# A change to a kernel

A Trainium2 kernel in Tile for eight cores. Each change is traced through the code before it is run; then its result is given, and at the end why.

## The inputs

From the reference program:

~~~python
kernel_name = 'mk_adaln_ffn_d2_seqx_r8_296993'
~~~

The reference program's inputs, by name, type and shape, before any split over the cores:

~~~text
x: bfloat16 [32, 32, 512]
cond_128: bfloat16 [32, 128]
fside_S_0: bfloat16 [32]
L0_cond_weight: bfloat16 [32, 8, 9]
L0_cond_c_weight: bfloat16 [32, 128]
L0_ffn_w_gate: bfloat16 [8, 170, 64]
L0_ffn_w_up: bfloat16 [8, 170, 64]
L0_ffn_w_down: bfloat16 [8, 64, 170]
L1_cond_W0: bfloat16 [128, 128]
L1_cond_b0: bfloat16 [128]
L1_cond_W1: bfloat16 [128, 128]
L1_cond_b1: bfloat16 [128]
L1_cond_W2: bfloat16 [128, 8]
L1_cond_b2: bfloat16 [8]
L1_cond_weight: bfloat16 [8, 32, 32, 1]
L1_cond_bias_k: bfloat16 [8, 32]
L1_ffn_gate_w: bfloat16 [32, 512]
L1_ffn_expert_w: bfloat16 [32, 512, 512]
L1_ffn_expert_b: bfloat16 [32, 512]
~~~

## The kernel

This version passes the check below. Lines that stand in the diff are not repeated here, as marked.

~~~python
import numpy as np
import ml_dtypes
from concourse import bass, mybir
F32 = mybir.dt.float32
BF = mybir.dt.bfloat16
U32 = mybir.dt.uint32
AF = mybir.ActivationFunctionType
ALU = mybir.AluOpType
AX = mybir.AxisListType
GROUPS = [list(range(8))]
CAP = 32
# ... lines 12 to 20 stand in the diff
    tr = [(1, 2, 3), (1, 4, 5), (1, 7, 6), (2, 4, 6), (2, 5, 7), (3, 4, 7), (3, 6, 5)]
    s = np.zeros((8, 8), np.float32)
    s[0, :] = 1.0
    for i in range(1, 8):
        s[i, i] = 1.0
        s[i, 0] = -1.0
    for a, b, c in tr:
        for p, q, r in ((a, b, c), (b, c, a), (c, a, b)):
            s[q, r] = 1.0
            s[p, r] = -1.0
    return s
S = _signs()
def _variants():
    out = []
    for a in range(4):
        pats, idx = [], []
        for k in range(8):
            p = (S[2 * a, k], S[2 * a + 1, k])
            if p not in pats:
                pats.append(p)
            idx.append(pats.index(p))
# ... lines 42 to 465 stand in the diff
~~~

## The check

Each version is built for the chip and then run in the instruction-level simulator with its race detector on. The run must end, and the outputs must be finite and agree with the reference within bounds. A version can fail by a data race, a semaphore race, a deadlock, NaN or inf, wrong values, a read of memory that it has not written, or a refusal by the build. The simulator fills memory that was never written with NaN and refuses most reads of bytes that still belong to an earlier tile. Tile gives a tile its slot at its first write; tiles of one tag take their slots in the order in which the code first writes them, while other ready work may be reordered; a deadlock over slots is found when the kernel is built. The race detector takes semaphore waits and drains, with what follows from them, as order. Queue order serves between TensorE's matmuls and transposes, except in the row-tile case below; on another engine it does not order a compute instruction's write after an earlier compute instruction's read, whatever the distance. It also counts as data races, when nothing orders them, two engines on one PSUM bank and 32-partition quadrant, reads included; two matmuls from different row tiles of one tiling mode into one bank and quadrant; and two Pool instructions in which different Q7 cores both read or both write the same 16 partitions, the cores being counted from each operand's start partition. A wait on an engine's compute instruction covers its earlier compute instructions. Most reads of SBUF or PSUM bytes last written under another tensor's name are refused, padding included.

## Change 1, to the kernel above

~~~diff
--- before.py
+++ after.py
@@ -12,9 +12,13 @@
 NW = 8 * 170 * 64
 def input_shard_spec():
     ax = ("core_a", "core_b", "hbm")
+    pair = ("core_a", "core_b")
     return {
         "x": (ax, None, None),
         "cond_128": (ax, None),
+        "L0_ffn_w_gate": (pair, "hbm", None),
+        "L0_ffn_w_up": (pair, "hbm", None),
+        "L0_ffn_w_down": (pair, None, "hbm"),
         "L1_ffn_expert_w": (ax, None, None),
     }
 def _signs():
@@ -42,424 +46,528 @@
         out.append((pats, idx))
     return out
 VAR = _variants()
+_COLS = {}
 def _consts():
     p = np.arange(128)
-    ident = np.eye(128)
-    m8 = (p[:, None] // 8 == p[None, :] // 8).astype(np.float32)
-    m32 = (p[:, None] // 32 == np.arange(4)[None, :]).astype(np.float32)
-    tri = (p[:, None] <= p[None, :]).astype(np.float32)
     sg = np.zeros((128, 16))
     for a in range(4):
         for v, (s0, s1) in enumerate(VAR[a][0]):
             sg[:64, a * 4 + v] = s0
             sg[64:, a * 4 + v] = s1
-    io = np.broadcast_to(np.arange(1, 33)[None, :], (128, 32))
-    ones = np.ones((128, 128))
-    return np.concatenate([ident, m8, m32, tri, sg, io, ones], 1).astype(ml_dtypes.bfloat16)
+    parts = {
+        "m8": p[:, None] // 8 == p[None, :] // 8,
+        "rep8": (p[:, None] == p[None, :] % 8),
+        "ident": np.eye(128),
+        "ones": np.ones((128, 128)),
+        "m32": p[:, None] // 32 == np.arange(4)[None, :],
+        "sgn": sg,
+        "pm": np.broadcast_to(np.array([1.0, -1.0, 1.0, -1.0])[None, :], (128, 4)),
+        "io0": np.broadcast_to(np.arange(0, 32)[None, :], (128, 32)),
+        "io1": np.broadcast_to(np.arange(1, 33)[None, :], (128, 32)),
+        "tri": p[:, None] <= p[None, :],
+    }
+    at, cols = 0, []
+    for name, v in parts.items():
+        v = np.asarray(v, np.float32)
+        _COLS[name] = (at, at + v.shape[1])
+        at += v.shape[1]
+        cols.append(v)
+    return np.concatenate(cols, 1).astype(ml_dtypes.bfloat16)
+def _down_blocks(i, kap):
+    j0 = i & 1
+    want = [(j0, S[i, 2 * kap]), (1 - j0, S[i, 2 * kap + 1])]
+    have = [(0, 1), (1, 1), (0, -1), (1, -1), (0, 1), (1, 1), (0, -1)]
+    for f in range(7):
+        for l in range(f + 1, 7):
+            if have[f] == want[0] and have[l] == want[1]:
+                return f, l + 1, l - f
+    raise AssertionError
 def kernel(tc, ins, outs):
     nc = tc.nc
     out = outs[0]
     V, A, G, T, SY = nc.vector, nc.scalar, nc.gpsimd, nc.tensor, nc.sync
+    ET = mybir.EngineType
     cn = _consts()
     NCN = cn.shape[1]
     table = nc.inline_tensor(cn, name="consts")
     with tc.sbuf_pool(name="sb", bufs=1) as sb, tc.psum_pool(name="ps", bufs=8) as ps:
         def pt(shape=(128, 512), dt=F32):
             return ps.tile(list(shape), dt, name="pt", tag="pt")
-        C = sb.tile([128, NCN], BF, name="C")
-        ident = C[:, 0:128]
-        m8 = C[:, 128:256]
-        m32 = C[:, 256:260]
-        tri = C[:, 260:388]
-        sgn = C[:, 388:404]
-        iot = C[:, 404:436]
-        ones = C[:, 436:564]
-        onesf = sb.tile([128, 128], F32, name="onesf")
-        V.memset(onesf[:], 1.0)
-        xp = sb.tile([128, 520], BF, name="xp")
-        V.memset(xp[:, 0:4], 0.0)
-        V.memset(xp[:, 516:520], 0.0)
-        cw0 = sb.tile([32, 72], BF, name="cw0")
-        wg = sb.tile([85, 8, 2, 64], BF, name="wg")
-        wu = sb.tile([85, 8, 2, 64], BF, name="wu")
-        wd = sb.tile([128, 4, 170], BF, name="wd")
+        def ptb():
+            return pt((128, 1024), BF)
+        def st(shape, dt=BF, name=None):
+            return sb.tile(list(shape), dt, name=name)
+        C = st([128, NCN], name="C")
+        K = {n: C[:, a:b] for n, (a, b) in _COLS.items()}
+        ident, ones, iot0, iot1 = K["ident"], K["ones"], K["io0"], K["io1"]
+        wgu = st([85, 2, 2, 64], name="wgu")
+        wd = st([128, 85], name="wd")
+        xp = st([128, 520], name="xp")
+        wcv = st([8, 32, 9], name="wcv")
+        SY.dma_start(out=wgu[:, 0], in_=ins["L0_ffn_w_gate"].rearrange("j o d -> o j d"))
+        A.dma_start(out=wgu[:, 1], in_=ins["L0_ffn_w_up"].rearrange("j o d -> o j d"))
+        SY.dma_start(out=wd[:], in_=ins["L0_ffn_w_down"].rearrange("j d h -> (j d) h"))
+        A.dma_start(out=wcv[:], in_=ins["L0_cond_weight"].rearrange("o c t -> c o t"))
         SY.dma_start(out=C[:], in_=table[:, :])
-        SY.dma_start(out=cw0[:], in_=ins["L0_cond_weight"].rearrange("o c t -> o (c t)"))
-        SY.dma_start(out=xp[:, 4:516], in_=ins["x"].rearrange("n c l -> (n c) l"))
-        A.dma_start(out=wg[:], in_=ins["L0_ffn_w_gate"].rearrange("j (p q) d -> p j q d", q=2))
-        A.dma_start(out=wu[:], in_=ins["L0_ffn_w_up"].rearrange("j (p q) d -> p j q d", q=2))
-        A.dma_start(out=wd[:], in_=ins["L0_ffn_w_down"].rearrange("j d h -> (j d) h").rearrange("(c p) h -> p c h", p=128))
-        cd = sb.tile([4, 128], BF, name="cd")
-        ccw = sb.tile([32, 128], BF, name="ccw")
-        fs = sb.tile([1, 32], BF, name="fs")
-        W0 = sb.tile([128, 128], BF, name="W0")
-        W1 = sb.tile([128, 128], BF, name="W1")
-        W2 = sb.tile([128, 8], BF, name="W2")
-        b0 = sb.tile([128, 1], BF, name="b0")
-        b1 = sb.tile([128, 1], BF, name="b1")
-        b2 = sb.tile([1, 8], BF, name="b2")
-        wc = sb.tile([8, 32, 4, 32], BF, name="wc")
-        bk = sb.tile([8, 32], BF, name="bk")
-        gw = sb.tile([32, 512], BF, name="gw")
-        eb = sb.tile([32, 512], BF, name="eb")
+        A.dma_start(out=xp[:, 4:516], in_=ins["x"].rearrange("n c l -> (n c) l"))
+        cd = st([4, 128], name="cd")
+        ccw = st([32, 128], name="ccw")
+        fs = st([1, 32], name="fs")
+        W0 = st([128, 128], name="W0")
+        W1 = st([128, 128], name="W1")
+        W2 = st([128, 8], name="W2")
+        b0 = st([128, 1], name="b0")
+        b1 = st([128, 1], name="b1")
+        b2 = st([1, 8], name="b2")
+        wc = st([8, 32, 4, 32], name="wc")
+        bk = st([8, 32], name="bk")
+        gw = st([32, 512], name="gw")
+        eb = st([32, 512], name="eb")
         SY.dma_start(out=cd[:], in_=ins["cond_128"][:, :])
         SY.dma_start(out=ccw[:], in_=ins["L0_cond_c_weight"][:, :])
-        SY.dma_start(out=fs[:], in_=ins["fside_S_0"][:].unsqueeze(0))
         SY.dma_start(out=W0[:], in_=ins["L1_cond_W0"][:, :])
         SY.dma_start(out=b0[:], in_=ins["L1_cond_b0"][:].unsqueeze(1))
+        SY.dma_start(out=fs[:], in_=ins["fside_S_0"][:].unsqueeze(0))
         SY.dma_start(out=W1[:], in_=ins["L1_cond_W1"][:, :])
         SY.dma_start(out=b1[:], in_=ins["L1_cond_b1"][:].unsqueeze(1))
         SY.dma_start(out=W2[:], in_=ins["L1_cond_W2"][:, :])
         SY.dma_start(out=b2[:], in_=ins["L1_cond_b2"][:].unsqueeze(0))
+        SY.dma_start(out=bk[:], in_=ins["L1_cond_bias_k"][:, :])
         for n in range(4):
-            G.dma_start(out=wc[:, :, n, :], in_=ins["L1_cond_weight"].rearrange("k o i u -> k o (i u)"))
-        SY.dma_start(out=bk[:], in_=ins["L1_cond_bias_k"][:, :])
+            SY.dma_start(out=wc[:, :, n, :], in_=ins["L1_cond_weight"].rearrange("k o i u -> k o (i u)"))
         SY.dma_start(out=gw[:], in_=ins["L1_ffn_gate_w"][:, :])
+        ew = [st([128, 4, 512], name=f"ew{e}") for e in range(4)]
+        for e in range(4):
+            for hf in range(2):
+                SY.dma_start(
+                    out=ew[e][:, hf * 2 : hf * 2 + 2, :],
+                    in_=ins["L1_ffn_expert_w"][e, hf * 256 : (hf + 1) * 256, :].rearrange("(c p) d -> p c d", p=128),
+                )
         SY.dma_start(out=eb[:], in_=ins["L1_ffn_expert_b"][:, :])
-        ew = [sb.tile([128, 4, 512], BF, name=f"ew{e}") for e in range(4)]
-        for e in range(4):
-            SY.dma_start(out=ew[e][:], in_=ins["L1_ffn_expert_w"][e].rearrange("(c p) d -> p c d", p=128))
-        wt = sb.tile([128, 9, 128], BF, name="wt")
-        cw3 = cw0[:].rearrange("o (c t) -> o t c", t=9)
-        wrep = sb.tile([32, 9, 16, 8], BF, name="wrep")
-        V.tensor_copy(wrep[:, 0:5], cw3[:, 0:5].unsqueeze(2).to_broadcast([32, 5, 16, 8]))
-        G.tensor_copy(wrep[:, 5:9], cw3[:, 5:9].unsqueeze(2).to_broadcast([32, 4, 16, 8]))
-        for t0 in range(0, 9, 4):
-            n = min(4, 9 - t0)
-            p = pt()
-            for t in range(n):
-                T.matmul(
-                    p[:, t * 128 : (t + 1) * 128],
-                    lhsT=wrep[:, t0 + t].rearrange("o r c -> o (r c)"),
-                    rhs=ident[0:32, 0:32].unsqueeze(1).to_broadcast([32, 4, 32]),
-                    start=True,
-                    stop=True,
-                )
-            V.tensor_tensor(
-                wt[:, t0 : t0 + n, :],
-                p[:, 0 : n * 128].rearrange("p (t f) -> p t f", t=n),
-                m8.unsqueeze(1).to_broadcast([128, n, 128]),
-                ALU.mult,
-            )
-        p = pt((128, 1024), BF)
-        T.transpose(p[:, 0:4], cd[:], ident[0:4, 0:4])
-        T.transpose(p[:, 4:36], ccw[:], ident[0:32, 0:32])
-        cT = sb.tile([128, 36], BF, name="cT")
-        V.tensor_copy(cT[:], p[:, 0:36])
-        cr = sb.tile([128, 4, 32], BF, name="cr")
+        with tc.manual_schedule(engines={ET.PE, ET.Activation, ET.DVE}):
+            _body(tc, nc, ins, out, locals())
+def _body(tc, nc, ins, out, env):
+    V, A, G, T, SY = nc.vector, nc.scalar, nc.gpsimd, nc.tensor, nc.sync
+    sb, st, pt, ptb, K = env["sb"], env["st"], env["pt"], env["ptb"], env["K"]
+    ident, ones, iot0, iot1 = K["ident"], K["ones"], K["io0"], K["io1"]
+    wgu, wd, xp, wcv = env["wgu"], env["wd"], env["xp"], env["wcv"]
+    cd, ccw, fs, W0, W1, W2 = (env[n] for n in ("cd", "ccw", "fs", "W0", "W1", "W2"))
+    b0, b1, b2, wc, bk, gw, eb, ew = (env[n] for n in ("b0", "b1", "b2", "wc", "bk", "gw", "eb", "ew"))
+    onesf = st([128, 128], F32, name="onesf")
+    acc = st([128, 3], F32, name="acc")
+    V.memset(acc[:], 0.0)
+    V.memset(onesf[:], 1.0 / NW)
+    V.memset(xp[:, 0:4], 0.0)
+    V.memset(xp[:, 516:520], 0.0)
+    warm = st([128, 512], name="warm")
+    V.memset(warm[:], 0.0)
+    p = pt()
+    for _ in range(5):
+        T.matmul(p[:], lhsT=warm[:, 0:128], rhs=warm[:], start=True, stop=True)
+    V.tensor_reduce(acc[0:85, 0:2], wgu[:].rearrange("p m j d -> p m (j d)"), axis=AX.X, op=ALU.add, apply_absolute_value=True)
+    V.tensor_reduce(acc[:, 2:3], wd[:], axis=AX.X, op=ALU.add, apply_absolute_value=True)
+    accs = st([128, 8, 3], F32, name="accs")
+    with tc.collective(replica_groups=GROUPS, shared_outs=[accs[:]], sems=1) as cc:
+        inc = cc.remote_dma_broadcast_einops(accs[:], acc[:], remote_sem=cc.sems[0], repeat="R p f -> S p R f")
+        cc.wait_inc(cc.sems[0], inc, acquire=[accs[:]])
+    wt = st([128, 9, 128], name="wt")
+    wv = wcv[:].rearrange("c o t -> c t o")
+    def conv_w(t0, n):
+        p = pt()
+        T.matmul(
+            p[:, 0 : n * 128],
+            lhsT=K["rep8"][0:8, :],
+            rhs=wv[:, t0 : t0 + n, :].unsqueeze(2).to_broadcast([8, n, 4, 32]),
+            start=True,
+            stop=True,
+        )
         V.tensor_tensor(
-            cr[:],
-            cT[:, 0:4].unsqueeze(2).to_broadcast([128, 4, 32]),
-            cT[:, 4:36].unsqueeze(1).to_broadcast([128, 4, 32]),
+            wt[:, t0 : t0 + n, :],
+            p[:, 0 : n * 128].rearrange("p (t f) -> p t f", t=n),
+            K["m8"].unsqueeze(1).to_broadcast([128, n, 128]),
             ALU.mult,
         )
-        fsr = sb.tile([1, 128], BF, name="fsr")
-        V.tensor_copy(fsr[:].rearrange("p (n c) -> p n c", n=4), fs[:].unsqueeze(1).to_broadcast([1, 4, 32]))
-        tot = {}
-        def absmean(name, raw, rows):
-            acc = sb.tile([128, 1], F32, name="acc" + name)
-            V.memset(acc[:], 0.0)
-            V.tensor_reduce(acc[0:rows, :], raw, axis=AX.X, op=ALU.add, apply_absolute_value=True)
-            p = pt()
-            T.matmul(p[:, 0:1], lhsT=onesf[:], rhs=acc[:], start=True, stop=True)
-            sc = sb.tile([128, 3], F32, name="sc" + name)
-            V.tensor_scalar(sc[:, 0:1], p[:, 0:1], 1.0 / NW, None, ALU.mult)
-            V.tensor_scalar(sc[:, 1:2], p[:, 0:1], 0.5 / NW, None, ALU.mult)
-            V.tensor_scalar(sc[:, 2:3], p[:, 0:1], -0.5 / NW, None, ALU.mult)
-            tot[name] = sc
-        tern = {}
-        for name, raw in (("g", wg), ("u", wu)):
-            absmean(name, raw[:].rearrange("p j q d -> p (j q d)"), 85)
-            sc = tot[name]
-            hi = sb.tile([85, 8, 2, 64], BF, name="hi" + name)
-            lo = sb.tile([85, 8, 2, 64], BF, name="lo" + name)
-            V.tensor_scalar(hi[:], raw[:], sc[0:85, 1:2], None, ALU.is_gt)
-            V.tensor_scalar(lo[:], raw[:], sc[0:85, 2:3], None, ALU.is_lt)
-            tt = sb.tile([85, 2, 4, 3, 64], BF, name="t" + name)
-            h5 = hi[:].rearrange("p (b j) q d -> p b j q d", j=2)
-            l5 = lo[:].rearrange("p (b j) q d -> p b j q d", j=2)
-            for q in range(2):
-                V.tensor_tensor(tt[:, q, :, 0:2, :], h5[:, :, :, q, :], l5[:, :, :, q, :], ALU.subtract)
-                V.tensor_copy(tt[:, q, :, 2, :], tt[:, q, :, 0, :])
-            tern[name] = tt
-        absmean("d", wd[:].rearrange("p c h -> p (c h)"), 128)
-        sc = tot["d"]
-        hid = sb.tile([128, 4, 170], BF, name="hid")
-        lod = sb.tile([128, 4, 170], BF, name="lod")
-        td = sb.tile([128, 4, 170], BF, name="td")
-        V.tensor_scalar(hid[:], wd[:], sc[:, 1:2], None, ALU.is_gt)
-        V.tensor_scalar(lod[:], wd[:], sc[:, 2:3], None, ALU.is_lt)
-        V.tensor_tensor(td[:], hid[:], lod[:], ALU.subtract)
-        fin = sb.tile([128, 1], F32, name="fin")
-        V.tensor_tensor(fin[:], tot["u"][:, 0:1], tot["d"][:, 0:1], ALU.mult)
-        U = sb.tile([128, 8, 4, 85], BF, name="U")
-        for m0 in range(0, 8, 2):
-            p = pt((128, 1024), BF)
-            pv = p[:, 0 : 8 * 86].rearrange("p (g c) -> p g c", c=86)
-            for mm in range(2):
-                for mi, mat in enumerate("gu"):
-                    for q in range(2):
-                        src = tern[mat][:, q, (m0 + mm) // 2, mm : mm + 2, :]
-                        T.transpose(pv[:, mm * 4 + mi * 2 + q, 0:85], src.rearrange("p j d -> p (j d)"), ident[0:85, 0:85])
-            A.copy(U[:, m0 : m0 + 2, :, :].rearrange("p m g c -> p (m g) c"), pv[:, :, 0:85])
-        tdT = sb.tile([85, 2, 2, 512], BF, name="tdT")
-        for q in range(2):
-            p = pt((128, 1024), BF)
-            for c in range(4):
-                T.transpose(
-                    p[0:85, c * 128 : (c + 1) * 128],
-                    td[:, c, :].rearrange("p (h q) -> p q h", q=2)[:, q, :],
-                    ident,
-                )
-            V.tensor_copy(tdT[:, 0, q, :], p[0:85, 0:512])
-            V.tensor_scalar(tdT[:, 1, q, :], p[0:85, 0:512], -1.0, None, ALU.mult)
-        xs = sb.tile([128, 4, 4, 128], BF, name="xs")
-        for a in range(4):
-            p = pt()
-            for t in range(9):
-                T.matmul(p[:, 0:128], lhsT=xp[:, a * 128 + t : a * 128 + t + 128], rhs=wt[:, t, :], start=(t == 0), stop=False)
-            T.matmul(p[:, 0:128], lhsT=ones, rhs=cr[:].rearrange("p n c -> p (n c)"), start=False, stop=False)
-            T.matmul(p[:, 0:128], lhsT=ones[0:1, :], rhs=fsr[:], start=False, stop=True)
-            nv = len(VAR[a][0])
+    conv_w(0, 4)
+    p = ptb()
+    T.transpose(p[:, 0:4], cd[:], ident[0:4, 0:4])
+    T.transpose(p[:, 4:36], ccw[:], ident[0:32, 0:32])
+    cT = st([128, 36], name="cT")
+    V.tensor_copy(cT[:], p[:, 0:36])
+    b01 = st([128, 2], F32, name="b01")
+    p = pt()
+    T.matmul(p[:, 0:24], lhsT=onesf[:], rhs=accs[:].rearrange("p r f -> p (r f)"), start=True, stop=True)
+    sc = st([128, 3], F32, name="sc")
+    V.tensor_reduce(sc[:], p[:, 0:24].rearrange("p (r f) -> p f r", f=3), axis=AX.X, op=ALU.add)
+    hi = st([85, 2, 128], name="hi")
+    lo = st([85, 2, 128], name="lo")
+    tt = st([85, 2, 3, 64], name="tt")
+    for m in range(2):
+        raw = wgu[:, m].rearrange("p j d -> p (j d)")
+        V.tensor_scalar(hi[:, m], raw, 2.0, sc[0:85, m : m + 1], ALU.mult, ALU.is_gt)
+        V.tensor_scalar(lo[:, m], raw, -2.0, sc[0:85, m : m + 1], ALU.mult, ALU.is_gt)
+    V.tensor_tensor(tt[:, :, 0:2, :].rearrange("p m j d -> p m (j d)"), hi[:], lo[:], ALU.subtract)
+    V.tensor_tensor(tt[:, :, 2, :], hi[:, :, 0:64], lo[:, :, 0:64], ALU.subtract)
+    p = ptb()
+    pv = p[:, 0 : 4 * 86].rearrange("p (g c) -> p g c", c=86)
+    for par in range(2):
+        for m in range(2):
+            T.transpose(pv[:, par * 2 + m, 0:85], tt[:, m, par : par + 2, :].rearrange("p j d -> p (j d)"), ident[0:85, 0:85])
+    us = st([128, 340], name="us")
+    V.tensor_copy(us[:].rearrange("p (g c) -> p g c", g=4), pv[:, :, 0:85])
+    hd = st([128, 85], name="hd")
+    ld = st([128, 85], name="ld")
+    td = st([128, 85], name="td")
+    V.tensor_scalar(hd[:], wd[:], 2.0, sc[:, 2:3], ALU.mult, ALU.is_gt)
+    V.tensor_scalar(ld[:], wd[:], -2.0, sc[:, 2:3], ALU.mult, ALU.is_gt)
+    V.tensor_tensor(td[:], hd[:], ld[:], ALU.subtract)
+    p = ptb()
+    T.transpose(p[0:85, 0:128], td[:], ident)
+    ds = st([85, 512], name="ds")
+    V.tensor_tensor(
+        ds[:].rearrange("p (v f) -> p v f", v=4),
+        p[0:85, 0:128].unsqueeze(1).to_broadcast([85, 4, 128]),
+        K["pm"][0:85, :].unsqueeze(2).to_broadcast([85, 4, 128]),
+        ALU.mult,
+    )
+    U = st([128, 8, 340], name="U")
+    D = st([85, 8, 448], name="D")
+    with tc.collective(replica_groups=GROUPS, shared_outs=[U[:], D[:]], sems=2) as cc:
+        inc = cc.remote_dma_broadcast_einops(U[:], us[:], remote_sem=cc.sems[0], repeat="R p f -> S p R f")
+        inc2 = cc.remote_dma_broadcast_einops(D[:], ds[:, 0:448], remote_sem=cc.sems[1], repeat="R p f -> S p R f")
+        cc.wait_inc(cc.sems[0], inc, acquire=[U[:]])
+        cc.wait_inc(cc.sems[1], inc2, acquire=[D[:]])
+    fin = st([128, 1], F32, name="fin")
+    V.tensor_tensor(fin[:], sc[:, 1:2], sc[:, 2:3], ALU.mult)
+    conv_w(4, 4)
+    conv_w(8, 1)
+    V.tensor_copy(b01[:, 0:1], b0[:])
+    V.tensor_copy(b01[:, 1:2], b1[:])
+    cr = st([128, 4, 32], name="cr")
+    V.tensor_tensor(
+        cr[:],
+        cT[:, 0:4].unsqueeze(2).to_broadcast([128, 4, 32]),
+        cT[:, 4:36].unsqueeze(1).to_broadcast([128, 4, 32]),
+        ALU.mult,
+    )
+    fsr = st([1, 128], name="fsr")
+    V.tensor_copy(fsr[:].rearrange("p (n c) -> p n c", n=4), fs[:].unsqueeze(1).to_broadcast([1, 4, 32]))
+    xs = st([128, 4, 4, 128], name="xs")
+    crf = cr[:].rearrange("p n c -> p (n c)")
+    def conv(a, on_act):
+        p = pt()
+        for t in range(9):
+            T.matmul(p[:, 0:128], lhsT=xp[:, a * 128 + t : a * 128 + t + 128], rhs=wt[:, t, :], start=(t == 0), stop=False)
+        T.matmul(p[:, 0:128], lhsT=ones, rhs=crf, start=False, stop=False)
+        T.matmul(p[:, 0:128], lhsT=ones[0:1, :], rhs=fsr[:], start=False, stop=True)
+        nv = len(VAR[a][0])
+        if on_act:
+            for v in range(nv):
+                A.activation(xs[:, a, v, :], p[:, 0:128], AF.Copy, scale=sgf[:, a * 4 + v : a * 4 + v + 1])
+        else:
             V.tensor_tensor(
                 xs[:, a, 0:nv, :],
                 p[:, 0:128].unsqueeze(1).to_broadcast([128, nv, 128]),
-                sgn[:, a * 4 : a * 4 + nv].unsqueeze(2).to_broadcast([128, nv, 128]),
+                K["sgn"][:, a * 4 : a * 4 + nv].unsqueeze(2).to_broadcast([128, nv, 128]),
                 ALU.mult,
             )
-        b01 = sb.tile([128, 2], F32, name="b01")
-        V.tensor_copy(b01[:, 0:1], b0[:])
-        V.tensor_copy(b01[:, 1:2], b1[:])
+    sgf = st([128, 16], F32, name="sgf")
+    V.tensor_copy(sgf[:], K["sgn"])
+    p = pt()
+    T.matmul(p[:, 0:4], lhsT=W0[:], rhs=cT[:, 0:4], start=True, stop=True)
+    h1 = st([128, 4], name="h1")
+    A.activation(h1[:], p[:, 0:4], AF.Gelu, bias=b01[:, 0:1])
+    conv(0, False)
+    p = pt()
+    T.matmul(p[:, 0:4], lhsT=W1[:], rhs=h1[:], start=True, stop=True)
+    h2 = st([128, 4], name="h2")
+    A.activation(h2[:], p[:, 0:4], AF.Gelu, bias=b01[:, 1:2])
+    conv(1, False)
+    p = pt()
+    T.matmul(p[0:4, 0:8], lhsT=h2[:], rhs=W2[:], start=True, stop=False)
+    T.matmul(p[0:4, 0:8], lhsT=ones[0:1, 0:4], rhs=b2[:], start=False, stop=True)
+    sm = st([4, 8], F32, name="sm")
+    sv = st([4, 4], F32, name="sv")
+    V.tensor_reduce(sv[:, 0:1], p[0:4, 0:8], axis=AX.X, op=ALU.max, negate=True)
+    A.activation(sm[:], p[0:4, 0:8], AF.Exp, bias=sv[:, 0:1], accum_out=sv[:, 1:2])
+    dum = st([128, 1], F32, name="dum")
+    conv(2, False)
+    V.reciprocal(sv[:, 2:3], sv[:, 1:2])
+    att = st([4, 8], name="att")
+    V.tensor_scalar(att[:], sm[:], sv[:, 2:3], None, ALU.mult)
+    A.activation(dum[:], onesf[:, 0:1], AF.Silu)
+    conv(3, True)
+    h = st([128, 8, 2, 85], name="h")
+    hT = st([85, 8, 2, 128], name="hT")
+    U5 = U[:].rearrange("p (b h) (q f) -> p b h q f", h=2, q=2)
+    def gate_up(k):
         p = pt()
-        T.matmul(p[:, 0:4], lhsT=W0[:], rhs=cT[:, 0:4], start=True, stop=True)
-        h1 = sb.tile([128, 4], BF, name="h1")
-        A.activation(h1[:], p[:, 0:4], AF.Gelu, bias=b01[:, 0:1])
-        p = pt()
-        T.matmul(p[:, 0:4], lhsT=W1[:], rhs=h1[:], start=True, stop=True)
-        h2 = sb.tile([128, 4], BF, name="h2")
-        A.activation(h2[:], p[:, 0:4], AF.Gelu, bias=b01[:, 1:2])
-        p = pt()
-        T.matmul(p[0:4, 0:8], lhsT=h2[:], rhs=W2[:], start=True, stop=False)
-        T.matmul(p[0:4, 0:8], lhsT=ones[0:1, 0:4], rhs=b2[:], start=False, stop=True)
-        sm = sb.tile([4, 8], F32, name="sm")
-        st = sb.tile([4, 4], F32, name="st")
-        V.tensor_reduce(st[:, 0:1], p[0:4, 0:8], axis=AX.X, op=ALU.max, negate=True)
-        A.activation(sm[:], p[0:4, 0:8], AF.Exp, bias=st[:, 0:1], accum_out=st[:, 1:2])
-        V.reciprocal(st[:, 2:3], st[:, 1:2])
-        att = sb.tile([4, 8], BF, name="att")
-        V.tensor_scalar(att[:], sm[:], st[:, 2:3], None, ALU.mult)
-        p = pt((128, 1024), BF)
-        T.transpose(p[0:8, 0:4], att[:], ident[0:4, 0:4])
-        attT = sb.tile([8, 4], BF, name="attT")
-        V.tensor_copy(attT[:], p[0:8, 0:4])
-        R = sb.tile([8, 4, 32], BF, name="R")
+        for a in range(4):
+            m = (2 * a) ^ k
+            T.matmul(
+                p[:, 0:340],
+                lhsT=xs[:, a, VAR[a][1][k], :],
+                rhs=U5[:, m // 2, :, m % 2, :],
+                start=(a == 0),
+                stop=(a == 3),
+            )
+        p4 = p[:, 0:340].rearrange("p (h m o) -> p h m o", h=2, m=2)
+        sl = sb.tile([128, 2, 85], F32, name="sl", tag="sl", bufs=3)
+        A.activation(sl[:], p4[:, :, 0, :], AF.Silu, scale=sc[:, 0:1])
+        V.tensor_tensor(h[:, k], p4[:, :, 1, :], sl[:], ALU.mult)
+    def h_t(k):
+        p = ptb()
+        for q in range(2):
+            T.transpose(p[0:85, q * 128 : (q + 1) * 128], h[:, k, q, :], ident)
+        dst = hT[:, k, :, :].rearrange("p q f -> p (q f)")
+        if k % 2 == 0:
+            A.copy(dst, p[0:85, 0:256])
+        else:
+            V.tensor_copy(dst, p[0:85, 0:256])
+    gate_up(0)
+    gate_up(1)
+    p = ptb()
+    T.transpose(p[0:8, 0:4], att[:], ident[0:4, 0:4])
+    attT = st([8, 4], name="attT")
+    V.tensor_copy(attT[:], p[0:8, 0:4])
+    R = st([8, 4, 32], name="R")
+    V.tensor_tensor(
+        R[:],
+        attT[:].unsqueeze(2).to_broadcast([8, 4, 32]),
+        bk[:].unsqueeze(1).to_broadcast([8, 4, 32]),
+        ALU.mult,
+    )
+    Rm = R[:].rearrange("p n o -> p (n o)")
+    gate_up(2)
+    h_t(0)
+    gate_up(3)
+    h_t(1)
+    pB = pt()
+    for o in range(32):
+        T.matmul(
+            pB[:, o * 4 : o * 4 + 4],
+            lhsT=wc[:, o, :, :].rearrange("k n i -> k (n i)"),
+            rhs=attT[:],
+            start=True,
+            stop=True,
+        )
+    T.matmul(pB[:, 128:129], lhsT=Rm, rhs=ones[0:8, 0:1], start=True, stop=True)
+    B = st([128, 4, 32], name="B")
+    V.tensor_tensor(
+        B[:],
+        pB[:, 0:128].rearrange("p (o n) -> p n o", n=4),
+        K["m32"].unsqueeze(2).to_broadcast([128, 4, 32]),
+        ALU.mult,
+    )
+    Bm = B[:].rearrange("p n o -> p (n o)")
+    ab = st([128, 1], F32, name="ab")
+    V.tensor_copy(ab[:], pB[:, 128:129])
+    gate_up(4)
+    h_t(2)
+    gate_up(5)
+    h_t(3)
+    gT = st([128, 4, 32], name="gT")
+    p = ptb()
+    for c in range(4):
+        T.transpose(p[:, c * 32 : c * 32 + 32], gw[:, c * 128 : (c + 1) * 128], ident[0:32, 0:32])
+    V.tensor_copy(gT[:].rearrange("p c e -> p (c e)"), p[:, 0:128])
+    gate_up(6)
+    h_t(4)
+    gate_up(7)
+    h_t(5)
+    acc2 = pt()
+    D4 = D[:].rearrange("p (b h) (v f) -> p b h v f", h=2, v=7)
+    def down(i):
+        for q in range(2):
+            for kap in range(4):
+                f, l, stp = _down_blocks(i, kap)
+                T.matmul(
+                    acc2[:, kap * 128 : (kap + 1) * 128],
+                    lhsT=hT[:, i, q, :],
+                    rhs=D4[:, (i >> 1) ^ kap, q, f:l:stp, :],
+                    start=(i == 0 and q == 0 and kap == 0),
+                    stop=(i == 7 and q == 1),
+                    skip_group_check=True,
+                )
+    down(0)
+    down(1)
+    h_t(6)
+    down(2)
+    down(3)
+    h_t(7)
+    for i in range(4, 8):
+        down(i)
+    x1 = st([128, 512], F32, name="x1")
+    x1b = st([128, 512], name="x1b")
+    pm = pt()
+    T.matmul(pm[:], lhsT=ones[0:8, :], rhs=Rm.unsqueeze(1).to_broadcast([8, 4, 128]), start=True, stop=True)
+    for hf in range(2):
+        sl_ = slice(hf * 256, hf * 256 + 256)
+        V.scalar_tensor_tensor(x1b[:, sl_], acc2[:, sl_], fin[:, 0:1], xp[:, 4 + hf * 256 : 260 + hf * 256], ALU.mult, ALU.add)
+    WT = [st([128, 4, 512], name=f"WT{e}") for e in range(4)]
+    def expert_t(e, c2, eng):
+        p = ptb()
+        for c in range(2):
+            for oc in range(4):
+                T.transpose(
+                    p[:, c * 512 + oc * 128 : c * 512 + oc * 128 + 128],
+                    ew[e][:, oc, (c2 * 2 + c) * 128 : (c2 * 2 + c + 1) * 128],
+                    ident,
+                )
+        dst = WT[e][:, c2 * 2 : c2 * 2 + 2, :].rearrange("p c f -> p (c f)")
+        if eng is V:
+            V.tensor_copy(dst, p[:])
+        else:
+            A.copy(dst, p[:])
+    x2T = st([128, 4, 128], name="x2T")
+    for c in range(4):
+        T.matmul(pm[:, c * 128 : (c + 1) * 128], lhsT=x1b[:, c * 128 : (c + 1) * 128], rhs=Bm, start=False, stop=True, skip_group_check=True)
+    x2 = st([128, 512], name="x2")
+    p2 = pt()
+    T.matmul(p2[:], lhsT=Bm, rhs=x1b[:], start=True, stop=True)
+    A.copy(x2T[:, 0:2].rearrange("p c f -> p (c f)"), pm[:, 0:256])
+    V.tensor_copy(x2T[:, 2:4].rearrange("p c f -> p (c f)"), pm[:, 256:512])
+    pl = pt()
+    for c in range(4):
+        T.matmul(pl[:, 0:32], lhsT=x2T[:, c, :], rhs=env_gT(gT, c), start=(c == 0), stop=(c == 3))
+    A.activation(x2[:], p2[:], AF.Identity, bias=ab[:, 0:1])
+    expert_t(0, 0, A)
+    mx = st([128, 8], F32, name="mx")
+    mi = st([128, 8], U32, name="mi")
+    V.max(mx[:], pl[:, 0:32])
+    V.max_index(mi[:], mx[:], pl[:, 0:32])
+    oe = st([128, 2, 32], name="oe")
+    V.tensor_tensor(
+        oe[:],
+        iot0.unsqueeze(1).to_broadcast([128, 2, 32]),
+        mi[:, 0:2].unsqueeze(2).to_broadcast([128, 2, 32]),
+        ALU.is_equal,
+    )
+    pp = pt()
+    T.matmul(pp[:, 0:32], lhsT=K["tri"], rhs=oe[:, 0, :], start=True, stop=False)
+    T.matmul(pp[:, 0:32], lhsT=K["tri"], rhs=oe[:, 1, :], start=False, stop=True)
+    expert_t(0, 1, A)
+    msk = st([128, 32], name="msk")
+    V.tensor_tensor(msk[:], oe[:, 0, :], oe[:, 1, :], ALU.add)
+    pos = st([128, 32], name="pos")
+    V.tensor_tensor(pos[:], pp[:, 0:32], msk[:], ALU.mult)
+    P = st([128, 32, CAP], name="P")
+    for hf in range(2):
         V.tensor_tensor(
-            R[:],
-            attT[:].unsqueeze(2).to_broadcast([8, 4, 32]),
-            bk[:].unsqueeze(1).to_broadcast([8, 4, 32]),
-            ALU.mult,
-        )
-        p = pt()
-        for o in range(32):
-            T.matmul(
-                p[:, o * 4 : o * 4 + 4],
-                lhsT=wc[:, o, :, :].rearrange("k n i -> k (n i)"),
-                rhs=attT[:],
-                start=True,
-                stop=True,
-            )
-        B = sb.tile([128, 4, 32], BF, name="B")
-        V.tensor_tensor(
-            B[:],
-            p[:, 0:128].rearrange("p (o n) -> p n o", n=4),
-            m32.unsqueeze(2).to_broadcast([128, 4, 32]),
-            ALU.mult,
-        )
-        Bm = B[:].rearrange("p n o -> p (n o)")
-        Rm = R[:].rearrange("p n o -> p (n o)")
-        p = pt()
-        T.matmul(p[:, 0:1], lhsT=Rm, rhs=ones[0:8, 0:1], start=True, stop=True)
-        ab = sb.tile([128, 1], F32, name="ab")
-        V.tensor_copy(ab[:], p[:, 0:1])
-        gT = sb.tile([128, 4, 32], BF, name="gT")
-        p = pt((128, 1024), BF)
-        for c in range(4):
-            T.transpose(p[:, c * 32 : c * 32 + 32], gw[:, c * 128 : (c + 1) * 128], ident[0:32, 0:32])
-        V.tensor_copy(gT[:].rearrange("p c e -> p (c e)"), p[:, 0:128])
-        h = sb.tile([128, 8, 2, 85], BF, name="h")
-        hT = sb.tile([85, 8, 2, 128], BF, name="hT")
-        for k in range(8):
-            p = pt()
-            for a in range(4):
-                T.matmul(
-                    p[:, 0:340],
-                    lhsT=xs[:, a, VAR[a][1][k], :],
-                    rhs=U[:, (2 * a) ^ k, :, :].rearrange("p g c -> p (g c)"),
-                    start=(a == 0),
-                    stop=(a == 3),
-                )
-            sl = sb.tile([128, 170], F32, name="sl", tag="sl", bufs=3)
-            A.activation(sl[:], p[:, 0:170], AF.Silu, scale=tot["g"][:, 0:1])
-            V.tensor_tensor(h[:, k, :, :].rearrange("p q c -> p (q c)"), p[:, 170:340], sl[:], ALU.mult)
-            p2 = pt((128, 1024), BF)
-            for q in range(2):
-                T.transpose(p2[0:85, q * 128 : (q + 1) * 128], h[:, k, q, :], ident)
-            A.copy(hT[:, k, :, :].rearrange("p q f -> p (q f)"), p2[0:85, 0:256])
-        acc = pt()
-        first = True
-        for i in range(8):
-            for q in range(2):
-                for k in range(8):
-                    neg = 0 if S[i, k] > 0 else 1
-                    j = i ^ k
-                    T.matmul(
-                        acc[:, k * 64 : (k + 1) * 64],
-                        lhsT=hT[:, i, q, :],
-                        rhs=tdT[:, neg, q, j * 64 : (j + 1) * 64],
-                        start=first,
-                        stop=(i == 7 and q == 1),
-                        skip_group_check=True,
-                    )
-                    first = False
-        x1 = sb.tile([128, 512], F32, name="x1")
-        x1b = sb.tile([128, 512], BF, name="x1b")
-        V.scalar_tensor_tensor(x1b[:], acc[:], fin[:, 0:1], xp[:, 4:516], ALU.mult, ALU.add)
-        V.scalar_tensor_tensor(x1[:], acc[:], fin[:, 0:1], xp[:, 4:516], ALU.mult, ALU.add)
-        x2T = sb.tile([128, 4, 128], BF, name="x2T")
-        p = pt()
-        for c in range(4):
-            T.matmul(p[:, c * 128 : (c + 1) * 128], lhsT=x1b[:, c * 128 : (c + 1) * 128], rhs=Bm, start=True, stop=False)
-            T.matmul(p[:, c * 128 : (c + 1) * 128], lhsT=ones[0:8, :], rhs=Rm, start=False, stop=True)
-        A.copy(x2T[:].rearrange("p c f -> p (c f)"), p[:])
-        x2 = sb.tile([128, 512], BF, name="x2")
-        p = pt()
-        T.matmul(p[:], lhsT=Bm, rhs=x1b[:], start=True, stop=True)
-        V.tensor_scalar(x2[:], p[:], ab[:, 0:1], None, ALU.add)
-        p = pt()
-        for c in range(4):
-            T.matmul(p[:, 0:32], lhsT=x2T[:, c, :], rhs=gT[:, c, :], start=(c == 0), stop=(c == 3))
-        lg = sb.tile([128, 32], F32, name="lg")
-        V.tensor_copy(lg[:], p[:, 0:32])
-        mx = sb.tile([128, 8], F32, name="mx")
-        mi = sb.tile([128, 8], U32, name="mi")
-        V.max(mx[:], lg[:])
-        V.max_index(mi[:], mx[:], lg[:])
-        idf = sb.tile([128, 2], F32, name="idf")
-        V.tensor_scalar(idf[:], mi[:, 0:2], 1.0, None, ALU.add)
-        oe1 = sb.tile([128, 32], BF, name="oe1")
-        oe2 = sb.tile([128, 32], BF, name="oe2")
-        msk = sb.tile([128, 32], BF, name="msk")
-        V.tensor_scalar(oe1[:], iot, idf[:, 0:1], None, ALU.is_equal)
-        V.tensor_scalar(oe2[:], iot, idf[:, 1:2], None, ALU.is_equal)
-        V.tensor_tensor(msk[:], oe1[:], oe2[:], ALU.add)
-        df = sb.tile([128, 4], F32, name="df")
-        V.tensor_tensor(df[:, 0:1], mx[:, 0:1], mx[:, 1:2], ALU.subtract)
-        A.activation(df[:, 1:2], df[:, 0:1], AF.Tanh, scale=0.5)
-        V.tensor_scalar(df[:, 2:3], df[:, 1:2], 0.5, 0.5, ALU.mult, ALU.add)
-        V.tensor_scalar(df[:, 3:4], df[:, 1:2], -0.5, 0.5, ALU.mult, ALU.add)
-        p = pt()
-        T.matmul(p[:, 0:32], lhsT=tri, rhs=msk[:], start=True, stop=True)
-        pos = sb.tile([128, 32], BF, name="pos")
-        V.tensor_tensor(pos[:], p[:, 0:32], msk[:], ALU.mult)
-        P = sb.tile([128, 32, CAP], BF, name="P")
-        V.tensor_tensor(
-            P[:],
-            iot.unsqueeze(1).to_broadcast([128, 32, CAP]),
-            pos[:].unsqueeze(2).to_broadcast([128, 32, CAP]),
+            P[:, hf * 16 : hf * 16 + 16],
+            iot1.unsqueeze(1).to_broadcast([128, 16, CAP]),
+            pos[:, hf * 16 : hf * 16 + 16].unsqueeze(2).to_broadcast([128, 16, CAP]),
             ALU.is_equal,
         )
-        Pf = P[:].rearrange("p e s -> p (e s)")
-        sbuf_send = sb.tile([128, 8, 4, 128], BF, name="sbuf_send")
-        XG = sb.tile([128, 8, 512], BF, name="XG")
-        for hf in range(2):
-            for c in range(4):
-                p = pt()
-                T.matmul(p[:], lhsT=x2[:, c * 128 : (c + 1) * 128], rhs=Pf[:, hf * 512 : (hf + 1) * 512], start=True, stop=True)
-                dst = sbuf_send[:, hf * 4 : hf * 4 + 4, c, :]
-                src = p[:].rearrange("p (s f) -> p s f", s=4)
-                if c % 2 == 0:
-                    A.copy(dst, src)
-                else:
-                    V.tensor_copy(dst, src)
-        with tc.collective(replica_groups=GROUPS, shared_outs=[XG[:]], sems=1) as cc:
-            (r0,) = cc.sems
-            inc = cc.remote_dma_broadcast_einops(
-                XG[:], sbuf_send[:].rearrange("p s c f -> p s (c f)"), remote_sem=r0, rearrange="R P S F -> S P R F"
+    Pf = P[:].rearrange("p e s -> p (e s)")
+    df = st([128, 4], F32, name="df")
+    V.tensor_tensor(df[:, 0:1], mx[:, 0:1], mx[:, 1:2], ALU.subtract)
+    XS = [st([128, 8, 2, 128], name=f"XS{i}") for i in range(2)]
+    XG = [st([128, 8, 256], name=f"XG{i}") for i in range(2)]
+    def gather(c, hf, eng):
+        p = pt()
+        T.matmul(p[:], lhsT=x2[:, c * 128 : (c + 1) * 128], rhs=Pf[:, hf * 512 : (hf + 1) * 512], start=True, stop=True)
+        dst = XS[c // 2][:, hf * 4 : hf * 4 + 4, c % 2, :]
+        src = p[:].rearrange("p (s f) -> p s f", s=4)
+        if eng is V:
+            V.tensor_copy(dst, src)
+        else:
+            A.copy(dst, src)
+    gather(0, 0, A)
+    gather(1, 0, A)
+    gather(0, 1, V)
+    gather(1, 1, A)
+    gather(2, 0, V)
+    gather(3, 0, A)
+    gather(2, 1, V)
+    gather(3, 1, A)
+    with tc.collective(replica_groups=GROUPS, shared_outs=[XG[0][:], XG[1][:]], sems=2) as cc:
+        incs = [
+            cc.remote_dma_broadcast_einops(
+                XG[i][:], XS[i][:].rearrange("p s c f -> p s (c f)"), remote_sem=cc.sems[i], rearrange="R P S F -> S P R F"
             )
-            cc.wait_inc(r0, inc, acquire=[XG[:]])
-        cwt = sb.tile([128, 32], BF, name="cwt")
-        tw = sb.tile([128, 32], BF, name="tw")
-        V.tensor_scalar(tw[:], oe1[:], df[:, 2:3], None, ALU.mult)
-        V.scalar_tensor_tensor(cwt[:], oe2[:], df[:, 3:4], tw[:], ALU.mult, ALU.add)
-        Pw = sb.tile([128, 32, CAP], BF, name="Pw")
-        V.tensor_tensor(Pw[:], P[:], cwt[:].unsqueeze(2).to_broadcast([128, 32, CAP]), ALU.mult)
-        Pwf = Pw[:].rearrange("p e s -> p (e s)")
-        PT = sb.tile([128, 8, 128], BF, name="PT")
-        p = pt((128, 1024), BF)
+            for i in range(2)
+        ]
+        for i in range(2):
+            cc.wait_inc(cc.sems[i], incs[i], acquire=[XG[i][:]])
+    V.scalar_tensor_tensor(x1[:], acc2[:], fin[:, 0:1], xp[:, 4:516], ALU.mult, ALU.add)
+    A.activation(df[:, 1:2], df[:, 0:1], AF.Tanh, scale=0.5)
+    expert_t(1, 0, A)
+    expert_t(1, 1, V)
+    V.tensor_scalar(df[:, 2:3], df[:, 1:2], 0.5, 0.5, ALU.mult, ALU.add)
+    V.tensor_scalar(df[:, 3:4], df[:, 1:2], -0.5, 0.5, ALU.mult, ALU.add)
+    cwt = st([128, 32], name="cwt")
+    tw = st([128, 32], name="tw")
+    V.tensor_scalar(tw[:], oe[:, 0, :], df[:, 2:3], None, ALU.mult)
+    V.scalar_tensor_tensor(cwt[:], oe[:, 1, :], df[:, 3:4], tw[:], ALU.mult, ALU.add)
+    expert_t(2, 0, A)
+    expert_t(2, 1, V)
+    expert_t(3, 0, A)
+    expert_t(3, 1, V)
+    XR = st([128, 4, 8, 8, 16], name="XR")
+    pf = []
+    def relay(c):
+        x4 = XG[c // 2][:].rearrange("p r (b s) -> p b r s", s=16)
+        V.tensor_copy(XR[:, c], x4[:, (c % 2) * 8 : (c % 2) * 8 + 8])
+    def ffn(c, g):
+        T.matmul(
+            pf[g][:],
+            lhsT=XR[:, c, g].rearrange("p r s -> p (r s)"),
+            rhs=WT[g // 2][:, c, :],
+            start=(c == 0),
+            stop=(c == 3),
+        )
+    Ys = [st([128, 4, 512], name=f"Ys{i}") for i in range(2)]
+    YR = [st([64, 8, 512], name=f"YR{i}") for i in range(2)]
+    for c in range(2):
+        relay(c)
+        for g in range(8):
+            if c == 0:
+                pf.append(pt())
+            ffn(c, g)
+    relay(2)
+    relay(3)
+    for g in range(8):
+        ffn(2, g)
+        ffn(3, g)
+        if g % 2 == 0:
+            A.copy(Ys[g // 4][:, g % 4, :], pf[g][:])
+        else:
+            V.tensor_copy(Ys[g // 4][:, g % 4, :], pf[g][:])
+    with tc.collective(replica_groups=GROUPS, shared_outs=[YR[0][:], YR[1][:]], sems=2) as cc:
+        incs = [
+            cc.remote_dma_broadcast_einops(
+                YR[i][:], Ys[i][:], remote_sem=cc.sems[i], rearrange="R (S s) g f -> S (g s) R f"
+            )
+            for i in range(2)
+        ]
+        for i in range(2):
+            cc.wait_inc(cc.sems[i], incs[i], acquire=[YR[i][:]])
+    Pw = st([128, 32, CAP], name="Pw")
+    V.tensor_tensor(Pw[:], P[:], cwt[:].unsqueeze(2).to_broadcast([128, 32, CAP]), ALU.mult)
+    Pwf = Pw[:].rearrange("p e s -> p (e s)")
+    PT = [st([64, 8, 128], name=f"PT{i}") for i in range(2)]
+    for i in range(2):
+        p = ptb()
         for c in range(8):
-            T.transpose(p[:, c * 128 : (c + 1) * 128], Pwf[:, c * 128 : (c + 1) * 128], ident)
-        A.copy(PT[:].rearrange("p c f -> p (c f)"), p[:])
-        cwT = sb.tile([32, 128], BF, name="cwT")
-        p = pt((128, 1024), BF)
-        T.transpose(p[0:32, 0:128], cwt[:], ident)
-        V.tensor_copy(cwT[:], p[0:32, 0:128])
-        WT = [sb.tile([128, 4, 512], BF, name=f"WT{e}") for e in range(4)]
-        for e in range(4):
-            for c2 in range(2):
-                p = pt((128, 1024), BF)
-                for c in range(2):
-                    for oc in range(4):
-                        T.transpose(
-                            p[:, c * 512 + oc * 128 : c * 512 + oc * 128 + 128],
-                            ew[e][:, oc, (c2 * 2 + c) * 128 : (c2 * 2 + c + 1) * 128],
-                            ident,
-                        )
-                dst = WT[e][:, c2 * 2 : c2 * 2 + 2, :].rearrange("p c f -> p (c f)")
-                if c2 == 0:
-                    V.tensor_copy(dst, p[:])
-                else:
-                    A.copy(dst, p[:])
-        XR = sb.tile([128, 32, 8, 16], BF, name="XR")
-        XG4 = XG[:].rearrange("p r (b s) -> p b r s", s=16)
-        for c in range(4):
-            eng = V if c % 2 == 0 else G
-            eng.tensor_copy(XR[:, c * 8 : (c + 1) * 8], XG4[:, c * 8 : (c + 1) * 8])
-        Ys = [sb.tile([128, 4, 512], BF, name=f"Ys{i}") for i in range(2)]
-        YR = sb.tile([128, 8, 512], BF, name="YR")
-        for g in range(8):
-            e = g // 2
-            p = pt()
-            for c in range(4):
-                T.matmul(
-                    p[:],
-                    lhsT=XR[:, c * 8 + g].rearrange("p r s -> p (r s)"),
-                    rhs=WT[e][:, c, :],
-                    start=(c == 0),
-                    stop=(c == 3),
-                )
-            if g % 2 == 0:
-                A.copy(Ys[g // 4][:, g % 4, :], p[:])
-            else:
-                V.tensor_copy(Ys[g // 4][:, g % 4, :], p[:])
-        with tc.collective(replica_groups=GROUPS, shared_outs=[YR[:]], sems=1) as cc:
-            (r0,) = cc.sems
-            inc = 0
-            for i in range(2):
-                inc += cc.remote_dma_broadcast_einops(
-                    YR[i * 64 : (i + 1) * 64, :, :], Ys[i][:], remote_sem=r0, rearrange="R (S s) g f -> S (g s) R f"
-                )
-            cc.wait_inc(r0, inc, acquire=[YR[:]])
-        p = pt()
+            o = c * 128 + i * 64
+            T.transpose(p[0:64, c * 128 : (c + 1) * 128], Pwf[:, o : o + 64], ident)
+        A.copy(PT[i][:].rearrange("p c f -> p (c f)"), p[0:64, :])
+    cwT = st([32, 128], name="cwT")
+    p = ptb()
+    T.transpose(p[0:32, 0:128], cwt[:], ident)
+    V.tensor_copy(cwT[:], p[0:32, 0:128])
+    p = pt()
+    T.matmul(p[:], lhsT=cwT[:], rhs=eb[:], start=True, stop=False)
+    for i in range(2):
         for c in range(8):
-            T.matmul(p[:], lhsT=PT[:, c, :], rhs=YR[:, c, :], start=(c == 0), stop=False)
-        T.matmul(p[:], lhsT=cwT[:], rhs=eb[:], start=False, stop=True)
-        res = sb.tile([128, 512], BF, name="res")
-        V.tensor_tensor(res[:], p[:], x1[:], ALU.add)
-        every = sb.tile([128, 8, 512], BF, name="every")
-        with tc.collective(replica_groups=GROUPS, shared_outs=[every[:]], sems=1) as cc:
-            (r0,) = cc.sems
-            inc = cc.remote_dma_broadcast_einops(every[:], res[:], remote_sem=r0, repeat="R p f -> S p R f")
-            cc.wait_inc(r0, inc, acquire=[every[:]])
-        SY.dma_start(
-            out=out.rearrange("(r n) c l -> (n c) r l", r=8), in_=every[:]
-        )
+            T.matmul(p[:], lhsT=PT[i][:, c, :], rhs=YR[i][:, c, :], start=False, stop=(i == 1 and c == 7))
+    res = st([128, 512], name="res")
+    V.tensor_tensor(res[:], p[:], x1[:], ALU.add)
+    every = st([128, 8, 512], name="every")
+    with tc.collective(replica_groups=GROUPS, shared_outs=[every[:]], sems=1) as cc:
+        (r0,) = cc.sems
+        inc = cc.remote_dma_broadcast_einops(every[:], res[:], remote_sem=r0, repeat="R p f -> S p R f")
+        cc.wait_inc(r0, inc, acquire=[every[:]])
+    SY.dma_start(out=out.rearrange("(r n) c l -> (n c) r l", r=8), in_=every[:])
+def env_gT(gT, c):
+    return gT[:, c, :]
~~~

### Trace

1. The diff, in order.
   - `input_shard_spec`: gate, up and down weights become sharded, two j per pair and half of the 170 by hbm.
   - `_consts`: named columns in `_COLS`; new `rep8`, `pm`, `io0`. `_down_blocks` is new.
   - Loads: `wgu` [85,2,2,64], `wd` [128,85] and `wcv` [8,32,9], all queued on SP or ACT.
   - `_body` runs under `manual_schedule` for PE, ACT and DVE. New collectives fill `accs`, then `U` and `D`.
   - PSUM: one tag `pt`, 8 slots. `acc2`, `pm`, `pB` and `pf[0..7]` are long-lived.
   - Gather and return collectives split into `XG[i]`/`YR[i]`, each half with its own semaphore; `PT[i]` has 64 partitions.

2. Sharding and the mean. The wgu rows are 85 of the 170, with 2 j per core. `acc` is memset, then filled in rows 0–84 for columns 0:2 and in all 128 rows for column 2, so rows 85–127 read zero. The gather gives `accs` [128,8,3]. `onesf` holds 1/NW, the matmul writes 24 columns, and the reduce over r gives three global means. Eight cores contribute 85·128 elements each, which is 87040 = NW. The test `2*raw > mean` equals the old `raw > 0.5*mean`. `lo` uses -2 with `is_gt`, the same as `raw < -0.5*mean`. The outputs are F32, so no low-precision sum arises.

3. Are U's blocks in the right order? `us` columns are (par, m, 85), where par 0 holds j0,j1 and par 1 holds j1,j0; `tt[:, :, 2]` repeats j0. Rank r = 2b+h. `U5[:, m // 2, :, m % 2, :]` gives (h, 170), so PSUM columns are (h, gate/up, 85). At k=0, a=0, m=0: b=0, par 0. At k=5, a=2, m=1: b=0, par 1, i.e. j=1,0. At k=7, a=3, m=1: b=0, par 1. The old code took j = mm:mm+2 with mm = m%2, the same order. `h[:, k, q]` is then half q, matching `D`'s h.

4. Does `_down_blocks` find every pair? The stored blocks are +0 +1 -0 -1 +0 +1 -0. Pairs starting at j0=0: ++ (0,1), +- (0,3), -+ (2,5), -- (2,3). Starting at j0=1: ++ (1,4), +- (1,2), -+ (3,4), -- (3,6). All eight exist. The slice f:l+1:l-f has two entries for steps 1 and 3. Output k=2kap needs j = i^2kap, pair (i>>1)^kap and parity i&1; k+1 flips the parity. Correct. `ds` is 512 wide, and 448 columns are sent into `D` [85,8,448].

5. `acc2` accumulation: start is set only at i=0, q=0, kap=0. That clears the bits of the whole bank, so kap 1–3 first overwrite and later trips add. The PSUM page of the Trainium skill states exactly this for one first_mm per bank and disjoint columns. For `pm`, one start matmul covers 512 columns with the bias, then four start=False matmuls add: the sum is the same as before. `pB` issues start 33 times, but every group is a single matmul; clearing bits leaves data. Closed.

6. conv_w: `rep8[0:8]` copies row c to partition p with p%8=c. The rhs is w[c,t,o] broadcast over 4. For n=4 that is 512 columns, one bank. Trips (0,4), (4,4), (8,1) cover t=0..8. The `m8` mask is as before, so the old values result. `xp` borders come from memsets and its middle from the DMA, disjoint bytes of one tile.

7. Can the slots deadlock in written order? Every temporary's last reader is written before a ninth live tile. Through down: `acc2`, then `pm`, `p2`, `pl`, `pp` and gather tiles, each with later-written reads. In the gathers `acc2` is live, plus one tile per gather, each released by its copy written right after. `acc2`'s last read is the `x1` line, before `pf`. At `pf[7]`'s first write the other seven slots hold `pf[0..6]` and the eighth belonged to an expert_t tile whose copy was written earlier. The next tile, the PT transpose, comes after all `pf` copies. `sl` has 3 buffers with its reader immediately after. The warm tile has no reader and frees after its matmuls. No cycle.

8. Two engines on one bank: `A.copy(... pm[:, 0:256])` and `V.tensor_copy(... pm[:, 256:512])` read one bank and the same quadrants. Could they collide? Tile serializes any same-bank pair of two engines within a tensor. The same covers ACT and DVE on `p4`. Row tiles: every operand starts at partition 0, so the K=8, 32, 64, 85 and 128 matmuls use the first row position.

9. Odd transposes: 85 bf16 columns at pitch 86, so each starts on a word and the pad is not read. `pv[:, :, 0:85]` reads written columns only.

10. Operand legality. `V.max` and `V.max_index` read `pl` from PSUM with `mx` in SBUF: one PSUM tensor. `oe` compares bf16 iota 0..31 with U32 indices; the skill's VectorE page says integer operands are converted to fp32, exact here. `ds` has one PSUM input. `A.activation(... AF.Copy, scale=sgf[...])` takes a per-partition F32 scale, a form the ScalarE page of the Trainium skill describes. GpSimd has no compute left.

11. Gather layout: `XS[c//2][:, dest, c%2, f]`, received as [128,8,256]. The view b=16 sliced (c%2)*8 gives g=0..7, and XR[:, c, g] equals the old c*8+g. c=3: XG[1], b 8..15. `ffn` uses `WT[g//2][:, c]`; c=0 starts and c=3 stops, each g in its own bank.

12. Return: `YR[i]` rows are (g s) = 64, with g=4i.. as in the old halves. `PT[i]` transposes columns c*128+i*64 for 64 slots, the matching half. The final sum starts with cwT·eb and stops at i=1, c=7. `x1` is written before `res`.

13. Semaphores: each half waits on its own `cc.sems[i]` with its own increment, so no increment can satisfy another wait. Every shared tile has a unique name and a single generation; sources `acc`, `us`, `ds`, `XS`, `Ys` are never rewritten. `accs`, `U`, `D`, `XG`, `YR` are acquired before their readers. Large tiles add to roughly 130 KiB, well under 208.

14. Weighing: no step leads to a fault. The riskiest new access is `U`/`D` and the 85-partition broadcast read by gate_up and down; `cc.wait_inc(cc.sems[0], inc, acquire=[U[:]])` and `cc.wait_inc(cc.sems[1], inc2, acquire=[D[:]])` close it. What remains open is only whether the builder accepts the 85-row remote source and the stepped slice, which no printed line denies. A pass is expected.

Verdict before the run: it passes the check (chance of passing: 77 in 100).

### Result

The version passed the check.

## Why change 1 passed

A near version deadlocked:

~~~text
concourse.bass_interp.DeadlockException: Deadlock detected!
Tile pt_715 (needed by I-716, InstMatmult from kernel.py::511) is waiting for a slot of tag 'pt' (without tag= or offset=, a tile's tag is its name) of pool 'ps' (bufs=8); all of that tag's slots are held by pt_457, pt_701, pt_703, pt_705, pt_707, pt_709, pt_711, pt_713.
If the tiles on a line above must be live at the same time, raise bufs= for their tag or give some of them another tag.
Core 0, ins I-718, InstMatmult from kernel.py::511 deadlocked waiting for instruction I-716, InstMatmult from kernel.py::511 to start in instruction I-718
[cut]
~~~

From that version to this one:

~~~diff
--- before.py
+++ after.py
@@ -400,5 +400,5 @@
     x1b = st([128, 512], name="x1b")
     pm = pt()
-    T.matmul(pm[:], lhsT=ones[0:8, :], rhs=Rm.unsqueeze(1).to_broadcast([8, 4, 128]), start=True, stop=False)
+    T.matmul(pm[:], lhsT=ones[0:8, :], rhs=Rm.unsqueeze(1).to_broadcast([8, 4, 128]), start=True, stop=True)
     for hf in range(2):
         sl_ = slice(hf * 256, hf * 256 + 256)
@@ -490,4 +490,5 @@
         for i in range(2):
             cc.wait_inc(cc.sems[i], incs[i], acquire=[XG[i][:]])
+    V.scalar_tensor_tensor(x1[:], acc2[:], fin[:, 0:1], xp[:, 4:516], ALU.mult, ALU.add)
     A.activation(df[:, 1:2], df[:, 0:1], AF.Tanh, scale=0.5)
     expert_t(1, 0, A)
@@ -556,5 +557,4 @@
     T.transpose(p[0:32, 0:128], cwt[:], ident)
     V.tensor_copy(cwT[:], p[0:32, 0:128])
-    V.scalar_tensor_tensor(x1[:], acc2[:], fin[:, 0:1], xp[:, 4:516], ALU.mult, ALU.add)
     p = pt()
     T.matmul(p[:], lhsT=cwT[:], rhs=eb[:], start=True, stop=False)
~~~

The tightest place is PSUM. All tiles share tag `pt` with eight slots, and the final FFN makes all eight live: `pf.append(pt())` runs eight times in the c=0 trip, and no `pf` tile can be released before its `ffn(3, g)` and copy. A ninth live tile therefore cannot exist.

The candidate is `acc2`, written by `down` and read last by the `x1` line. In this version `V.scalar_tensor_tensor(x1[:], acc2[:], ...)` stands straight after the gather collective, before `pf` is filled, so its slot is free in time.

The near version had that line after the `cwT` copy. Its message shows the count: `pt_715` waits while `pt_457` and the seven tiles `pt_701` to `pt_713` hold all eight slots. `pt_457` is `acc2`, the only earlier tile of the tag with a read still to come there, and `pt_715` is the eighth `pf` tile. The other line of the diff, the `stop` of the first `pm` matmul, moves no read and no first write of a tile. The cycle follows from the code: the `x1` read came after the `pf` copies on DVE, which `manual_schedule` covers, and those copies need the matmuls that wait for the slot. The rule is in the message: tiles of one tag that must be live at the same time need as many `bufs` slots.

The rest holds by its layout: the `_down_blocks` pairs all exist, `acc2` starts its bank once, and each collective half has its own semaphore and acquired buffer.

On a chip. No chip run of this version is shown, and a pass in the simulator leaves that open.

The trace in hindsight. The forecast was right. Step 7 decided it: it placed the `x1` read before `pf` and counted `pf[0..6]` plus one slot for `pf[7]`. Its words that the eighth slot "belonged to an expert_t tile" are a guess; the code only shows that some slot is free, because `acc2` is released.

Step 13's "roughly 130 KiB" counts large tiles only: those of 2 KiB or more sum to about 131 KiB per partition (WT, ew and YR 16 KiB each), and all the printed tiles to about 152 KiB, still below 208. The block pairs of step 4, the 33 starts of step 5 and the 87040 of step 2 recount correctly.

The pass settles step 14's doubts for build and simulator: the 85-row remote source and the stepped slice are accepted.

To carry over. When a kernel keeps as many accumulators of one PSUM tag live as the pool has slots, check that the last read of every earlier long-lived tile of that tag is written before the last accumulator's first write, above all when the engines' order is fixed by hand.
